# A change to a kernel

A Trainium2 kernel in Tile. Each change is traced through the code before it is run; then its result is given, and at the end why.

## The inputs

The reference program's inputs, by name, type and shape:

~~~text
x: float32 [16, 128, 256]
ctx_2048: float32 [16, 128, 256]
L0_attn_Wq: float32 [256, 2048]
L0_attn_bq: float32 [2048]
L0_attn_Wcmp: float32 [256, 1]
L0_attn_bcmp: float32 [1]
L0_attn_Wk: float32 [256, 128]
L0_attn_bk: float32 [128]
L0_attn_Wv: float32 [256, 128]
L0_attn_bv: float32 [128]
L0_attn_Wlk: float32 [256, 2048]
L0_attn_blk: float32 [2048]
L0_attn_Wlv: float32 [256, 2048]
L0_attn_blv: float32 [2048]
L0_attn_qn_w: float32 [128]
L0_attn_kn_w: float32 [128]
L0_attn_Wo: float32 [2048, 256]
L0_attn_bo: float32 [256]
L0_xattn_Wq: float32 [256, 256]
L0_xattn_bq: float32 [256]
L0_xattn_Wkv: float32 [256, 512]
L0_xattn_bkv: float32 [512]
L0_xattn_Wp: float32 [256, 256]
L0_xattn_bp: float32 [256]
L0_ffn_w_gate_up: float32 [2048, 256]
L0_ffn_w_down: float32 [256, 1024]
L1_attn_Wq: float32 [256, 256]
L1_attn_Wk: float32 [256, 256]
L1_attn_Wv: float32 [256, 256]
L1_attn_Wo: float32 [256, 256]
L1_xattn_context_lens: int32 [1]
L1_xattn_Wq: float32 [256, 256]
L1_xattn_bq: float32 [256]
L1_xattn_gq: float32 [256]
L1_xattn_Wk: float32 [256, 256]
L1_xattn_bk: float32 [256]
L1_xattn_gk: float32 [256]
L1_xattn_Wv: float32 [256, 256]
L1_xattn_bv: float32 [256]
L1_xattn_Wk_img: float32 [256, 256]
L1_xattn_bk_img: float32 [256]
L1_xattn_gk_img: float32 [256]
L1_xattn_Wv_img: float32 [256, 256]
L1_xattn_bv_img: float32 [256]
L1_xattn_Wo: float32 [256, 256]
L1_xattn_bo: float32 [256]
L1_ffn_gate_w: float32 [16, 256]
L1_ffn_w1: float32 [16, 352, 256]
L1_ffn_w2: float32 [16, 256, 176]
L1_ffn_shared_w1: float32 [704, 256]
L1_ffn_shared_w2: float32 [256, 352]
~~~

## The kernel

This version passes the check below. Parts that the changes do not touch are left out, as marked.

~~~python
import math
from contextlib import ExitStack
import numpy as np
import concourse.bass as bass
import concourse.tile as tile
from concourse import mybir
from concourse._compat import with_exitstack
from concourse.masks import make_identity
F32 = mybir.dt.float32
BF16 = mybir.dt.bfloat16
U8 = mybir.dt.uint8
U16 = mybir.dt.uint16
AF = mybir.ActivationFunctionType
ALU = mybir.AluOpType
AX = mybir.AxisListType
PSUM = bass.MemoryType.PSUM
P = 128
HID = 256
NB = 16
NT = NB * P
NG = 4
G = 512
NEG = -1e30
ROUND = 12582912.0
def bc(ap, axis, n):
    a = ap.unsqueeze(axis)
    shape = list(a.shape)
    shape[axis] = n
    return a.to_broadcast(shape)
@with_exitstack
def decoder(ctx: ExitStack, tc: tile.TileContext, w: dict, out: bass.AP):
    nc = tc.nc
    const = ctx.enter_context(tc.tile_pool(name="const", bufs=1))
    stat = ctx.enter_context(tc.tile_pool(name="stat", bufs=4))
    def exp_tables():
        nc.scalar.preload_act_table_set("natural_log_exp_and_others")
    exp_tables()
    xT = [const.tile([P, 2, G], F32, name=f"xT{g}") for g in range(NG)]
    xs = [const.tile([P, HID], F32, name=f"x{t}") for t in range(NB)]
# ... lines 40 to 42 left out
    ctxT_dram = w["ctxT"].rearrange("(k p) n -> p k n", p=P)
    def xTt(t, k):
        return xT[t // 4][:, k, (t % 4) * P : (t % 4 + 1) * P]
    ident = const.tile([P, P], F32, name="ident")
    make_identity(nc, ident)
    ident16 = const.tile([P, P], BF16, name="ident16")
    nc.vector.tensor_copy(ident16, ident)
    eps5 = const.tile([P, 1], F32, name="eps5")
    nc.gpsimd.memset(eps5, 1e-5)
    eps6 = const.tile([P, 1], F32, name="eps6")
    nc.gpsimd.memset(eps6, 1e-6)
    def load_w(pool, name, engine=None):
        ap = w[name]
        k, n = ap.shape[0] // P, ap.shape[1]
        t = pool.tile([P, k, n], F32, name=f"w_{name}")
        (engine or nc.sync).dma_start(out=t, in_=ap.rearrange("(k p) n -> p k n", p=P))
        return t
    def load_row(pool, ap, name, tag=None, bufs=None):
        n = ap.shape[0]
        kw = {} if tag is None else {"tag": tag, "bufs": bufs}
        t = pool.tile([P, n], F32, name=name, **kw)
        nc.gpsimd.dma_start(out=t, in_=ap.partition_broadcast(P))
        return t
    def rsqrt(dst, src, scale, eps):
        nc.scalar.activation(dst, src, AF.Ln, bias=eps, scale=scale)
        nc.scalar.activation(dst, dst, AF.Exp, scale=-0.5)
    def norm(g, last=False):
        mv = stat.tile([P, 4, 2], F32, tag="ln_mv", name="ln_mv")
        for i in range(4):
            st = stat.tile([P, 6], F32, tag="ln_st", name="ln_st")
            nc.vector.bn_stats(out=st, in_=xs[4 * g + i])
            nc.vector.bn_aggr(out=mv[:, i, :], in_=st)
        rstd = stat.tile([P, 4], F32, tag="ln_rstd", name="ln_rstd")
        rsqrt(rstd, mv[:, :, 1], 1.0, eps5)
        for i in range(4):
            t = 4 * g + i
            nc.vector.tensor_scalar(
                xs[t], xs[t], mv[:, i, 0:1], rstd[:, i : i + 1], ALU.subtract, ALU.mult
            )
            if last:
                nc.sync.dma_start(out=out[t * P : (t + 1) * P, :], in_=xs[t])
    def norm_T(g, k, psum, tag):
        pt = psum.tile([P, 4, P], F32, tag=tag, name="ln_pt")
        for i in range(4):
            nc.tensor.transpose(pt[:, i, :], xs[4 * g + i][:, k * P : (k + 1) * P], ident)
        nc.scalar.copy(xT[g][:, k, :], pt.rearrange("p a b -> p (a b)"))
    def layernorm(g, psum, tag, last=False):
        norm(g, last)
        if not last:
            for k in range(2):
                norm_T(g, k, psum, tag)
    def split3(a, parts):
        for n, part in enumerate(parts):
            nc.vector.tensor_copy(part, a)
            if n < 2:
                nc.vector.tensor_tensor(a, a, part, ALU.subtract)
    NH, D = 16, 128
    NC4 = P // 4
    NK = NC4 + P
    with ExitStack() as ph:
        pool = ph.enter_context(tc.tile_pool(name="l0a", bufs=1))
        wk = ph.enter_context(tc.tile_pool(name="l0a_k", bufs=2))
        ps = ph.enter_context(tc.tile_pool(name="l0a_ps", bufs=2, space=PSUM))
        wcmp = pool.tile([P, 2, 1], F32, name="wcmp")
        nc.sync.dma_start(out=wcmp, in_=w["L0_attn_Wcmp"].rearrange("(k p) n -> p k n", p=P))
        rope_t = pool.tile([P, 4, 32], F32, name="rope_t")
# ... lines 109 to 114 left out
        wts, bias = {}, {}
        for hg in range(4):
            cols = slice(hg * G, (hg + 1) * G)
            for nm in ("Wlk", "Wq", "Wlv"):
                t = wts[nm, hg] = pool.tile([P, 2, G], F32, name=f"{nm}_{hg}")
# ... lines 120 to 127 left out
            t = wts["Wo", hg] = pool.tile([P, 4, HID], F32, name=f"Wo_{hg}")
            nc.sync.dma_start(out=t, in_=w["L0_attn_Wo"][cols, :].rearrange("(h p) n -> p h n", p=P))
        blv = pool.tile([P, NH], F32, name="blv")
# ... lines 131 to 134 left out
        mask = pool.tile([P, 2, NK], BF16, name="mask")
# ... lines 136 to 147 left out
        gains = pool.tile([P, 64], F32, name="gains")
        nc.vector.tensor_tensor(gains, qn[:, 64:128], kn[:, 64:128], ALU.mult)
        def rope_tables(gain, at, scale, name):
            a = pool.tile([P, 2, 32], F32, name=f"{name}_a")
            b = pool.tile([P, 2, 32], F32, name=f"{name}_b")
            cos, sin = rope_t[:, at, :], rope_t[:, at + 1, :]
            for o, s, wt, k in (
                (a[:, 0, :], cos, gain[:, 0:32], scale),
                (a[:, 1, :], sin, gain[:, 0:32], scale),
                (b[:, 0, :], sin, gain[:, 32:64], -scale),
                (b[:, 1, :], cos, gain[:, 32:64], scale),
            ):
                nc.vector.scalar_tensor_tensor(o, s, k, wt, ALU.mult, ALU.mult)
            return a, b
# ... lines 162 to 165 left out
        def rope(dst, y, tables):
            a, b = tables
            nh = y.shape[1]
            ta = wk.tile([P, 4, 2, 32], F32, tag="rope_a", name="rope_a")
            tb = wk.tile([P, 4, 2, 32], F32, tag="rope_b", name="rope_b")
# ... lines 171 to 179 left out
        entT = pool.tile([P, 2, NB * NC4], F32, name="entT")
        ckT = pool.tile([P, NB * NC4], F32, name="ckT")
        wcmp_b = pool.tile([P, 2, P], F32, name="wcmp_b")
        nc.vector.tensor_copy(wcmp_b, wcmp.to_broadcast([P, 2, P]))
        cvz = [pool.tile([P, 4, D], F32, name=f"cvz{n}") for n in range(3)]
        for t in cvz:
            nc.gpsimd.memset(t, 0.0)
        def entries(g):
            pl = ps.tile([P, NC4 * 4, 4], F32, tag="proj", name="pl")
# ... lines 189 to 192 left out
            lg = wk.tile([P, P, 4], F32, tag="big0", name="lg", bufs=1)
            nc.vector.tensor_scalar(lg, pl, bcmp, None, ALU.add)
            mx = wk.tile([P, P], F32, tag="mx0", name="mx0", bufs=1)
# ... lines 196 to 201 left out
            for k in range(2):
                we = wk.tile([P, P, 4], F32, tag="big1", name="we", bufs=1)
                nc.gpsimd.tensor_tensor(we, lg, xT[g][:, k, :].rearrange("p (c r) -> p c r", r=4), ALU.mult)
                nc.vector.tensor_reduce(entT[:, k, g * P : (g + 1) * P], we, AX.X, ALU.add)
        def entry_keys(g):
            pk = ps.tile([P, D], F32, tag="proj", name="pk")
# ... lines 208 to 211 left out
            ck = wk.tile([P, 1, D], F32, tag="ck", name="ck", bufs=1)
            nc.vector.tensor_tensor(ck[:, 0, :], pk, bk_c, ALU.add)
            sq = wk.tile([P, D], F32, tag="cksq", name="cksq", bufs=1)
            ss = stat.tile([P, 1], F32, tag="ckss", name="ckss")
            nc.scalar.activation(sq, ck[:, 0, :], AF.Square, accum_out=ss)
            rs = stat.tile([P, 1], F32, tag="ckrs", name="ckrs")
# ... lines 218 to 222 left out
        def entry_keysT(g, ck):
            pt = ps.tile([P, P], F32, tag="tp", name="pt0")
            nc.tensor.transpose(pt, ck[:, 0, :], ident)
            nc.scalar.copy(ckT[:, g * P : (g + 1) * P], pt)
        def entry_values(b):
            pv = ps.tile([P, D], F32, tag="tp", name="pv0")
            for k in range(2):
                ent = wk.tile([P, 4, NC4], F32, tag="ent", name="ent")
                nc.gpsimd.tensor_copy(ent, bc(entT[:, k, b * NC4 : (b + 1) * NC4], 1, 4))
                nc.tensor.matmul(
                    pv, lhsT=ent.rearrange("p a b -> p (a b)"), rhs=wv_c[:, k, :], start=k == 0, stop=k == 1
                )
            for h in range(4):
                r = slice(NC4 * h, NC4 * h + NC4)
                nc.vector.tensor_tensor(cvz[b % 3][r, h, :], pv[r], bv_c[r], ALU.add)
        def project(b, hg, nm):
            pp = ps.tile([P, 4, D], F32, tag="proj", name="proj")
            for k in range(2):
                nc.tensor.matmul(
                    pp.rearrange("p h d -> p (h d)"), lhsT=xTt(b, k), rhs=wts[nm, hg][:, k, :], start=k == 0, stop=k == 1
                )
            return pp
        def normed(b, hg, st, nm, bn, n):
            pp = project(b, hg, nm)
            t = st[nm] = wk.tile([P, 4, D], F32, tag=f"raw_{nm}", name=f"raw_{nm}")
            nc.vector.tensor_tensor(t, pp, bias[bn, hg].rearrange("p (h d) -> p h d", h=4), ALU.add)
            sq = wk.tile([P, 4, D], F32, tag="sq", name="sq")
            nc.scalar.activation(sq, t, AF.Square)
            nc.vector.tensor_reduce(st["ss"][:, n, :], sq, AX.X, ALU.add)
            rope(t, t, (rope_k, rope_q)[n])
            if n == 0:
                nc.gpsimd.tensor_tensor(t[:, :, 64:128], t[:, :, 64:128], bc(gains, 1, 4), ALU.mult)
        def norms(st):
            rs = st["rs"] = stat.tile([P, 2, 4], F32, tag="rms_rs", name="rms_rs")
            rsqrt(rs, st["ss"], 1.0 / D, eps6)
            nc.gpsimd.tensor_tensor(st["Wlk"], st["Wlk"], bc(rs[:, 0, :], 2, D), ALU.mult)
        def values(b, hg, st):
            pp = project(b, hg, "Wlv")
            t = st["Wlv"] = wk.tile([P, 4, D], F32, tag="raw_Wlv", name="raw_Wlv", bufs=3)
            nc.scalar.copy(t, pp)
        def transposed(b, st):
            kT = st["kT"] = wk.tile([P, 4, NK], F32, tag="kT", name="kT")
            nc.gpsimd.tensor_copy(kT[:, :, 0:NC4], bc(ckT[:, b * NC4 : (b + 1) * NC4], 1, 4))
            qT = st["qT"] = wk.tile([P, 4, P], F32, tag="qT", name="qT")
            for nm, dst in (("Wlk", kT[:, :, NC4:NK]), ("Wq", qT)):
                pt = ps.tile([P, 4, P], F32, tag="tp", name="tp_qk")
                for h in range(4):
                    nc.tensor.transpose(pt[:, h, :], st[nm][:, h, :], ident)
                nc.scalar.copy(dst, pt)
        def scores(st):
            sc = ps.tile([P, 2, G], F32, tag="sc", name="sc", bufs=1)
# ... lines 274 to 288 left out
            cs = wk.tile([P, 4, NC4], F32, tag="csc", name="csc")
# ... lines 290 to 292 left out
            nm = stat.tile([P, 4], F32, tag="lm", name="lm")
# ... lines 294 to 297 left out
            sums = stat.tile([P, 2, 4], F32, tag="sums", name="sums")
            pls = st["pls"] = wk.tile([P, 4, P], F32, tag="pls", name="pls")
# ... lines 300 to 308 left out
            t8 = stat.tile([P, 4, 8], F32, tag="t8", name="t8")
            rep = wk.tile([P, 4, NC4], F32, tag="crep", name="crep")
# ... lines 311 to 315 left out
            m = stat.tile([P, 4], F32, tag="cm", name="cm")
# ... lines 317 to 319 left out
            pcs = st["pcs"] = wk.tile([P, 4, NC4], F32, tag="pcs", name="pcs")
# ... lines 321 to 326 left out
        def weightsT(st):
            pt = ps.tile([P, 4, P], F32, tag="tp", name="tp_p")
            for h in range(4):
                nc.tensor.transpose(pt[:, h, :], st["pls"][:, h, :], ident)
            st["plT"] = wk.tile([P, 4, P], F32, tag="plT", name="plT")
            nc.scalar.copy(st["plT"], pt)
            pt = ps.tile([P, P], F32, tag="tp", name="tp_c")
            nc.tensor.transpose(pt, st["pcs"].rearrange("p h c -> p (h c)"), ident)
            st["pcT"] = wk.tile([P, P], F32, tag="pcT", name="pcT")
            nc.vector.tensor_copy(st["pcT"], pt)
        def contexts(b, st):
            pm = ps.tile([P, 4, P], F32, tag="pm", name="pm", bufs=1)
            for h in range(4):
                nc.tensor.matmul(pm[:, h, :], lhsT=st["Wlv"][:, h, :], rhs=st["plT"][:, h, :], start=True, stop=False)
                nc.tensor.matmul(pm[:, h, :], lhsT=cvz[b % 3][:, h, :], rhs=st["pcT"], start=False, stop=True)
            st["mT"] = wk.tile([P, 4, P], F32, tag="mT", name="mT")
            nc.scalar.activation(st["mT"], pm, AF.Copy, scale=0.5)
        outs = {}
        def output(b, hg, st):
            if hg == 0:
                outs[b] = ps.tile([P, HID], F32, tag="po", name="po", bufs=1)
# ... lines 348 to 357 left out
        def output_bias():
            pb = ps.tile([P, HID], F32, tag="po", name="pb", bufs=1)
            for h in range(NH):
                rep = wk.tile([P, P], F32, tag="blv_b", name="blv_b")
                nc.gpsimd.tensor_copy(rep, blv[:, h : h + 1].to_broadcast([P, P]))
                nc.tensor.matmul(pb, lhsT=rep, rhs=wts["Wo", h // 4][:, h % 4, :], start=h == 0, stop=h == NH - 1)
            nc.vector.scalar_tensor_tensor(bo, pb, 0.5, bo, ALU.mult, ALU.add)
            for t in range(NB):
                nc.gpsimd.tensor_tensor(xs[t], xs[t], bo, ALU.add)
        steps = [(b, hg) for b in range(NB) for hg in range(4)]
        states, cks = {}, {}
        def at(n):
            return (*steps[n], states[n]) if 0 <= n < len(steps) else None
        with tc.manual_schedule(engines={mybir.EngineType.PE}):
            entries(0)
            for n in range(len(steps) + 6):
                if n < len(steps):
                    states[n] = {"ss": stat.tile([P, 2, 4], F32, tag="rms_ss", name="rms_ss")}
# ... lines 376 to 412 left out
    with ExitStack() as ph:
        pool = ph.enter_context(tc.tile_pool(name="l0x", bufs=1))
        kT = pool.tile([P, 8, NT], BF16, name="kT")
        vq = pool.tile([P, NB, HID], BF16, name="vq")
        sv = pool.tile([P, 2], F32, name="sv")
# ... lines 418 to 421 left out
        rows3 = [pool.tile([P, 16, 64], BF16, name=f"rows3_{i}") for i in range(4)]
        for t in rows3:
            nc.gpsimd.memset(t, 0.0)
        qz = [pool.tile([P, 2, 8, P], BF16, name=f"qz{i}") for i in range(4)]
        for t in qz:
            nc.gpsimd.memset(t, 0.0)
        def quantised(wk, lhsT, weights, bias, scale, psum, tag):
            pq = psum.tile([P, 16, 16], F32, tag=tag, name="pq")
# ... lines 430 to 433 left out
            a = wk.tile([P, 16, 16], F32, tag="qa", name="qa", bufs=2)
            nc.vector.tensor_tensor(a, pq, bias.rearrange("p (h d) -> p h d", h=16), ALU.add)
            s = stat.tile([P, 16], F32, tag="qs", name="qs")
            nc.vector.tensor_reduce(s, a, AX.X, ALU.max, apply_absolute_value=True)
            nc.vector.tensor_scalar(s, s, scale / 127.0, 1e-8, ALU.mult, ALU.max)
            r = stat.tile([P, 16], F32, tag="qr", name="qr")
# ... lines 440 to 444 left out
        def transposed3(rows, psum, tag):
            pt = psum.tile([P, 8, P], BF16, tag=tag, name="pt3")
            for i in range(8):
                nc.tensor.transpose(pt[:, i, :], rows[:, 2 * i : 2 * i + 2, :].rearrange("p h d -> p (h d)"), ident16)
            return pt
        def query_rows(t, wk, psum, tag):
            a, s = quantised(wk, lambda k: xTt(t, k), wq, bq, 0.25, psum, tag)
            rows = rows3[2 + t % 2]
            nc.vector.tensor_scalar(
                rows[:, :, 0:48].rearrange("p h (r d) -> p h r d", r=3), bc(a, 2, 3), ROUND, ROUND, ALU.add, ALU.subtract
            )
            return rows, s
        def query_cols(t, rows, psum, tag):
            pt = transposed3(rows, psum, tag)
            for hh in range(2):
                half = slice(64 * hh, 64 * hh + 64)
                nc.scalar.copy(qz[t % 4][half, hh], pt[half])
            return qz[t % 4]
        qs = {}
        with tc.tile_pool(name="l0x_1", bufs=1) as p1, tc.tile_pool(name="l0x_p0", bufs=2, space=PSUM) as ps0:
            ctxT = p1.tile([P, 2, NT], F32, name="ctxT")
# ... lines 466 to 469 left out
            bv = p1.tile([P, 2], F32, name="bv_x")
            nc.gpsimd.dma_start(out=bv, in_=w["L0_xattn_bv2"])
            vT = p1.tile([P, 2, NT], F32, name="vT")
            vqT = p1.tile([P, 2, NT], BF16, name="vqT")
            for c in range(2):
                for g in range(NG):
                    pv = ps0.tile([P, G], F32, tag="pv", name="pv")
# ... lines 477 to 487 left out
            rv = stat.tile([P, 2], F32, tag="rv", name="rv")
# ... lines 489 to 492 left out
            for t4 in range(NG):
                pt = ps0.tile([P, 4, 2, P], BF16, tag="pt3", name="ptv")
# ... lines 495 to 518 left out
        wp4 = pool.tile([P, 4, HID], F32, name="wp4")
# ... lines 520 to 523 left out
        ln255 = pool.tile([P, 1], F32, name="ln255")
        nc.gpsimd.memset(ln255, math.log(255.0))
        wk = ph.enter_context(tc.tile_pool(name="l0x_k", bufs=2))
        ps = ph.enter_context(tc.tile_pool(name="l0x_ps", bufs=1, space=PSUM))
        groups = {}
        def group(gp):
            ssum = stat.tile([P, 2, 16], F32, tag="ssum", name="ssum", bufs=3)
            ot = wk.tile([P, 2, 2, 2 * P], F32, tag="ot", name="ot")
            groups[gp] = (None, ssum, ot)
        def scores(gp, i, u, half, hh, st):
            qT, sq = qs[2 * gp + u]
            s = ps.tile([P, 2, G], F32, tag="s", name="s", bufs=3)
# ... lines 536 to 547 left out
        def exponent(st):
            nm = stat.tile([P, 2], F32, tag="snm", name="snm")
            nc.vector.tensor_reduce(nm, st["mx"], AX.X, ALU.max, negate=True)
            st["nm"] = stat.tile([P, 2], F32, tag="snl", name="snl")
            nc.scalar.activation(st["nm"], nm, AF.Identity, bias=ln255)
        def weights8(gp, i, u, hh, st):
            a = wk.tile([P, 2 * G], U16, tag="a", name="a", bufs=5)
            nc.scalar.activation(
                a.bitcast(U8),
                st["e"][hh].rearrange("p a b -> p (a b)"),
                AF.Exp,
                bias=st["nm"][:, hh : hh + 1],
                accum_out=groups[gp][1][:, u, 2 * i + hh : 2 * i + hh + 1],
            )
            at = wk.tile([P, 8, P], U16, tag="at", name="at", bufs=4)
            nc.sync.dma_start_transpose(out=at, in_=a)
            st["at"].append(at)
        def spread(u, hh, st, aT):
            nc.gpsimd.tensor_copy(
                aT[:, :, hh, u * P : (u + 1) * P].rearrange("p (b j) q -> p b j q", j=2),
                st["at"][hh].bitcast(U8).rearrange("p b (q j) -> p b j q", j=2),
            )
        def context(i, chunks, aT, o):
            c = i // 4
            for n in chunks:
                nc.tensor.matmul(
                    o.rearrange("p a b -> p (a b)"),
                    lhsT=vq[:, n, c * P : (c + 1) * P],
                    rhs=aT[:, n].rearrange("p a b -> p (a b)"),
                    start=n == 0,
                    stop=n == NB - 1,
                )
        def sums(gp):
            _, ssum, ot = groups[gp]
            r = stat.tile([P, 2, 16], F32, tag="or", name="or")
            nc.vector.reciprocal(r, ssum)
            rbs = []
            for u in range(2):
                rb = wk.tile([P, 16, 16], F32, tag="rb", name="rb")
                nc.vector.tensor_copy(rb, bc(r[:, u, :], 2, 16))
                rbs.append(rb)
            groups[gp] = (rbs, ssum, ot)
        def divide(gp, u):
            rbs, _, ot = groups[gp]
            pt = ps.tile([P, 2, P], F32, tag="misc", name="pt_r")
            for c in range(2):
                nc.tensor.transpose(pt[:, c, :], rbs[u][:, 8 * c : 8 * c + 8, :].rearrange("p h d -> p (h d)"), ident)
            own = ot[:, :, :, u * P : (u + 1) * P]
            nc.vector.tensor_tensor(own, own, bc(pt, 2, 2), ALU.mult)
        def output(gp, u):
            ot, t = groups[gp][2], 2 * gp + u
            py = ps.tile([P, HID], F32, tag="misc", name="py")
            for c in range(4):
                nc.tensor.matmul(
                    py, lhsT=ot[:, c // 2, c % 2, u * P : (u + 1) * P], rhs=wp4[:, c, :], start=c == 0, stop=c == 3
                )
            nc.vector.tensor_tensor(xs[t], xs[t], py, ALU.add)
        steps = [(gp, i, u) for gp in range(NB // 2) for i in range(8) for u in range(2)]
        states, aTs, os = {}, {}, {}
        turns = {(7, 0): (0, 3), (7, 1): (3, 6), (8, 0): (6, 8), (8, 1): (8, 11), (9, 0): (11, 13), (9, 1): (13, 16)}
        with tc.manual_schedule(engines={mybir.EngineType.PE}):
            rows = {}
            for n in range(len(steps) + 12):
                now = steps[n] if n < len(steps) else None
                if now is not None:
                    if n % 16 == 0:
                        group(n // 16)
                    states[n] = {
                        "e": [wk.tile([P, 2, 2 * G], F32, tag="e", name="e", bufs=4) for _ in range(2)],
                        "mx": stat.tile([P, 2, 2], F32, tag="smx", name="smx"),
                        "at": [],
                    }
                for part in range(2):
                    for hh in range(2):
# ... lines 622 to 625 left out
                        if 0 <= q < len(steps) and turn in turns:
                            gp, i, _ = steps[q]
                            if turn == (7, 0):
                                os[gp, i] = ps.tile([P, 2, 2 * P], F32, tag="o", name="o")
# ... lines 630 to 639 left out
                    if 0 <= n - 2 < len(steps):
                        gp, i, u = steps[n - 2]
                        if part == 0 and u == 0:
                            aTs[gp, i] = wk.tile([P, NB, 2, 2 * P], BF16, tag="aT", name="aT")
# ... lines 644 to 664 left out
    with ExitStack() as ph:
        pool = ph.enter_context(tc.tile_pool(name="l0f", bufs=1))
        wk = ph.enter_context(tc.tile_pool(name="l0f_k", bufs=2))
        ps = ph.enter_context(tc.tile_pool(name="l0f_ps", bufs=2, space=PSUM))
        wgu = load_w(pool, "L0_ffn_gu")
        wd = load_w(pool, "L0_ffn_d")
        NI = 1024 // P
        with tc.manual_schedule(engines={mybir.EngineType.Activation}):
            for g in range(NG):
                hT = []
                for i in range(NI):
                    pgu = []
                    for n, tag in enumerate(("gate", "up")):
                        pp = ps.tile([P, G], F32, tag=tag, name=tag)
# ... lines 679 to 682 left out
                    h = wk.tile([P, G], F32, tag="h", name="h", bufs=NI + 4)
# ... lines 684 to 686 left out
                for i4 in range(4):
                    t = 4 * g + i4
                    py = ps.tile([P, HID], F32, tag="py", name="py")
                    for i in range(NI):
                        nc.tensor.matmul(
                            py, lhsT=hT[i][:, i4 * P : (i4 + 1) * P], rhs=wd[:, i, :], start=i == 0, stop=i == NI - 1
                        )
                    nc.vector.tensor_tensor(xs[t], xs[t], py, ALU.add)
            exp_tables()
            for g in range(NG):
                layernorm(g, ps, "py")
    def own_rows(pool, rows, name):
        d = rows // 4
        m = pool.tile([P, 4], F32, name=name)
        nc.gpsimd.memset(m, 1.0)
        for at in range(0, P, rows):
            for base, step, cm in ((0, -d, 1), (d - 1, d, -1)):
                nc.gpsimd.affine_select(
                    out=m[at : at + rows],
                    in_=m[at : at + rows],
                    compare_op=ALU.is_ge,
                    fill=0.0,
                    base=base,
                    pattern=[[step, 4]],
                    channel_multiplier=cm,
                )
        return m
    def places(pool, d, name):
        n = 32 // d
        m = pool.tile([P, HID // d, n, d], F32, name=name)
        nc.gpsimd.memset(m, 0.0)
        by_place = m.rearrange("p (c r j) q d -> p c r j q d", r=n, j=4)
        for r in range(n):
            for c in range(2):
                nc.gpsimd.memset(by_place[:, c, r, :, r, :], 1.0)
        return m
    def placed(v, own, d, dst):
        nc.gpsimd.tensor_tensor(dst, bc(v.rearrange("p (h d) -> p h d", d=d), 2, 32 // d), own, ALU.mult)
    def masked_keys(wk, kT, own):
        kz = wk.tile([P, 4, P], F32, tag="kz", name="kz", bufs=4)
        nc.gpsimd.tensor_tensor(kz, bc(kT, 1, 4), bc(own, 2, P), ALU.mult)
        return kz
    def attend_scores(wk, psum, qT, kz, blocks, mask):
        sc = psum.tile([P, 2, 4, P], F32, tag="sc", name="sc", bufs=2)
        if mask is not None:
            for b in range(2):
                nc.tensor.matmul(
                    sc[:, b].rearrange("p j k -> p (j k)"), lhsT=ident16, rhs=mask, start=True, stop=False
                )
        for b, r in enumerate(blocks):
            nc.tensor.matmul(
                sc[:, b].rearrange("p j k -> p (j k)"),
                lhsT=qT[r],
                rhs=kz[r].rearrange("p j k -> p (j k)"),
                start=mask is None,
                stop=True,
            )
        sc = sc.rearrange("p b j k -> p (b j) k")
        mx = stat.tile([P, 8], F32, tag="amx", name="amx")
        nc.vector.tensor_reduce(mx, sc, AX.X, ALU.max)
        pr = wk.tile([P, 8, P], F32, tag="pr", name="pr", bufs=4)
        nc.vector.tensor_tensor(pr, sc, bc(mx, 2, P), ALU.subtract)
        nc.scalar.activation(pr, pr, AF.Exp)
        return pr
    def attend_transpose(wk, psum, pr):
        prT = wk.tile([P, 8, P], F32, tag="prT", name="prT", bufs=4)
        for b in range(2):
            pt = psum.tile([P, 4, P], F32, tag="tp", name="tp", bufs=2)
            for j in range(4):
                nc.tensor.transpose(pt[:, j, :], pr[:, 4 * b + j, :], ident)
            nc.scalar.copy(prT[:, 4 * b : 4 * b + 4, :], pt)
        return prT
    def attend_context(prTs, v, ones, o, head):
        n = v.shape[2]
        for i in range(2):
            for r in range(n):
                for j in range(4):
                    nc.tensor.matmul(
                        o[32 * j : 32 * j + 32, i, :],
                        lhsT=(v[:, head + 4 * r + j] if i == 0 else ones[:, 4 * r]).rearrange("p q d -> p (q d)"),
                        rhs=prTs[r // 2][:, 4 * (r % 2) + j, :],
                        start=r == 0,
                        stop=r == n - 1,
                    )
    def attend_divide(wk, o):
        rs = wk.tile([P, P], F32, tag="ors", name="ors", bufs=2)
        nc.vector.reciprocal(rs, o[:, 1, :])
        oT = wk.tile([P, P], F32, tag="oT", name="oT", bufs=4)
        nc.vector.tensor_tensor(oT, o[:, 0, :], rs, ALU.mult)
        return oT
    def attend_weights(pool, name, d):
        n = 32 // d
        t = pool.tile([P, 2, HID], F32, name=f"z_{name}")
        src = w[name].rearrange("(c r j d) n -> r j d c n", c=2, r=n, j=4)
        for j in range(4):
            for r in range(n):
                at = 32 * j + r * d
                nc.sync.dma_start(out=t[at : at + d], in_=src[r, j])
        return t
    def attend_output(psum, t, oTs, wz):
        py = psum.tile([P, HID], F32, tag="misc", name="py", bufs=1)
        for c, oT in enumerate(oTs):
            nc.tensor.matmul(py, lhsT=oT, rhs=wz[:, c, :], start=c == 0, stop=c == 1)
        nc.vector.tensor_tensor(xs[t], xs[t], py, ALU.add)
    with ExitStack() as ph:
        pool = ph.enter_context(tc.tile_pool(name="l1a", bufs=1))
        wk = ph.enter_context(tc.tile_pool(name="l1a_k", bufs=2))
        ps = ph.enter_context(tc.tile_pool(name="l1a_ps", bufs=1, space=PSUM))
# ... lines 795 to 797 left out
        wz = attend_weights(pool, "L1_attn_WoT", D1)
        own1 = own_rows(pool, 32, "own1")
        ones1 = places(pool, D1, "ones1")
        causal = pool.tile([P, 4, P], BF16, name="causal")
        nc.gpsimd.memset(causal, 0.0)
        nc.gpsimd.affine_select(
            out=causal, in_=causal, compare_op=ALU.is_ge, fill=NEG, base=0, pattern=[[0, 4], [-1, P]], channel_multiplier=1
        )
        o2 = ps.tile([P, 2, 2, P], F32, name="o2")
        vs, qkT = {}, {}
        def project_a(g, n, c):
            pp = ps.tile([P, G], F32, tag="misc", name="proj")
            for k in range(2):
                nc.tensor.matmul(
                    pp, lhsT=wqk[n][:, k, c * P : (c + 1) * P], rhs=xT[g][:, k, :], start=k == 0, stop=k == 1
                )
            t = qkT[g, n, c] = wk.tile([P, G], F32, tag=f"qkT{n}{c}", name=f"qkT{n}{c}")
            nc.scalar.activation(t, pp, AF.Copy, scale=1.0 / math.sqrt(D1) if n == 0 else 1.0)
        def values_a(t):
            pp = ps.tile([P, HID], F32, tag="misc", name="proj_v")
            for k in range(2):
                nc.tensor.matmul(pp, lhsT=xTt(t, k), rhs=wv[:, k, :], start=k == 0, stop=k == 1)
            v = wk.tile([P, HID], F32, tag="v", name="v")
            nc.scalar.copy(v, pp)
            vs[t] = wk.tile([P, HID // D1, 4, D1], F32, tag="vz", name="vz", bufs=3)
            placed(v, ones1, D1, vs[t])
        steps = [(t, c, e) for t in range(NB) for c in range(2) for e in range(2)]
        kzs, prs, prTs, oTs = {}, {}, {}, {}
# ... lines 826 to 858 left out
    with ExitStack() as ph:
        pool = ph.enter_context(tc.tile_pool(name="l1x", bufs=1))
        wk = ph.enter_context(tc.tile_pool(name="l1x_k", bufs=2))
        ps = ph.enter_context(tc.tile_pool(name="l1x_ps", bufs=1, space=PSUM))
        D2 = 16
        wx = [load_w(pool, f"L1_xattn_{nm}") for nm in ("Wq", "Wk_img")]
        rows = [
            [load_row(pool, w[f"L1_xattn_{nm}"], f"r_{nm}") for nm in pair] for pair in (("bq", "gq"), ("bk_img", "gk_img"))
        ]
        nc.vector.tensor_scalar_mul(rows[0][1], rows[0][1], 0.25)
        wv = load_w(pool, "L1_xattn_Wv_img")
        wz = attend_weights(pool, "L1_xattn_Wo", D2)
        own2 = own_rows(pool, 64, "own2")
        ones2 = places(pool, D2, "ones2")
# ... lines 873 to 876 left out
        o2 = ps.tile([P, 2, 2, P], F32, name="o2")
        ctx, flat, cols, kzs, vs = {}, {}, {}, {}, {}
        def lhs(t, n):
            if n == 0:
                return lambda k: xTt(t, k)
            return lambda k: ctx[t][:, k, :]
        def load_ctx(t):
            ctx[t] = wk.tile([P, 2, P], F32, tag="ctxT", name="ctxT", bufs=4)
            nc.sync.dma_start(out=ctx[t], in_=ctxT_dram[:, :, t * P : (t + 1) * P])
        def normed(t, n):
            bias, gain = rows[n]
            pp = ps.tile([P, HID], F32, tag="misc", name="proj")
            for k in range(2):
                nc.tensor.matmul(pp, lhsT=lhs(t, n)(k), rhs=wx[n][:, k, :], start=k == 0, stop=k == 1)
            a = flat[t, n] = wk.tile([P, HID], F32, tag=f"na{n}", name=f"na{n}", bufs=3)
            nc.vector.tensor_tensor(a, pp, bias, ALU.add)
            sq = wk.tile([P, HID], F32, tag="nsq", name="nsq")
            ss = stat.tile([P, 1], F32, tag="nss", name="nss")
            nc.scalar.activation(sq, a, AF.Square, accum_out=ss)
            rs = stat.tile([P, 1], F32, tag="nrs", name="nrs")
            rsqrt(rs, ss, 1.0 / HID, eps6)
            nc.vector.scalar_tensor_tensor(a, a, rs, gain, ALU.mult, ALU.mult)
        def normedT(t, n):
            a = flat.pop((t, n))
            pt = ps.tile([P, 2, P], F32, tag="tp", name="pt_n", bufs=2)
            for c in range(2):
                nc.tensor.transpose(pt[:, c, :], a[:, c * P : (c + 1) * P], ident)
            aT = cols[t, n] = wk.tile([P, 2, P], F32, tag=f"aT{n}", name=f"aT{n}", bufs=3)
            nc.scalar.copy(aT, pt)
            if n == 1:
                for c in range(2):
                    kzs[t, c] = masked_keys(wk, aT[:, c, :], own2)
        def values_x(t):
            pp = ps.tile([P, HID], F32, tag="misc", name="proj_v")
            for k in range(2):
                nc.tensor.matmul(pp, lhsT=ctx[t][:, k, :], rhs=wv[:, k, :], start=k == 0, stop=k == 1)
            v = wk.tile([P, HID], F32, tag="v", name="v")
            nc.vector.tensor_tensor(v, pp, bv, ALU.add)
            vs[t] = wk.tile([P, HID // D2, 2, D2], F32, tag="vz", name="vz", bufs=5)
            placed(v, ones2, D2, vs[t])
        steps = [(t, c) for t in range(NB) for c in range(2)]
        prs, prTs, oTs = {}, {}, {}
        for t in range(2):
            load_ctx(t)
        with tc.manual_schedule(engines={mybir.EngineType.PE}):
# ... lines 922 to 928 left out
            for n in range(len(steps) + 14):
                if n < len(steps):
                    t, c = steps[n]
                    if c == 0 and t + 2 < NB:
                        load_ctx(t + 2)
                    blocks = [slice(64 * b, 64 * b + 64) for b in range(2)]
                    prs[n] = attend_scores(wk, ps, cols[t, 0][:, c, :], kzs.pop((t, c)), blocks, None)
                if 0 <= n - 3 < len(steps):
                    t, c = steps[n - 3]
                    attend_context([prTs.pop(n - 3)], vs[t], ones2, o2[:, c], 8 * c)
                    oTs[t, c] = attend_divide(wk, o2[:, c])
                if 0 <= n - 2 < len(steps):
                    prTs[n - 2] = attend_transpose(wk, ps, prs.pop(n - 2))
                t, r = n // 2, n % 2
                if r == 0:
                    if t + 1 < NB:
                        normedT(t + 1, 0)
                        normedT(t + 1, 1)
                    if t + 2 < NB:
                        normed(t + 2, 0)
                        normed(t + 2, 1)
                    if t >= 6 and (t - 6) % 4 == 0 and (t - 6) // 4 < NG:
                        norm_T((t - 6) // 4, 0, ps, "misc")
                        norm_T((t - 6) // 4, 1, ps, "misc")
                else:
                    if t + 2 < NB:
                        values_x(t + 2)
                    if 0 <= t - 2 < NB:
                        attend_output(ps, t - 2, [oTs.pop((t - 2, c)) for c in range(2)], wz)
                        if (t - 2) % 4 == 3:
                            norm((t - 2) // 4)
    with ExitStack() as ph:
        pool = ph.enter_context(tc.tile_pool(name="l1f", bufs=1))
        wk = ph.enter_context(tc.tile_pool(name="l1f_k", bufs=2))
        ps = ph.enter_context(tc.tile_pool(name="l1f_ps", bufs=2, space=PSUM))
        NE, IE, IS = 16, 176, 352
        NR = NE * IE
        NI = NR // P
        wr = load_w(pool, "L1_ffn_gate_wT")
        wg = load_w(pool, "L1_ffn_w1g")
        wu = load_w(pool, "L1_ffn_w1u")
        wsh = load_w(pool, "L1_ffn_shared_w1T")
        wd = load_w(pool, "L1_ffn_w2T")
        wsd = pool.tile([P, 3, HID], F32, name="wsd")
        nc.sync.dma_start(out=wsd[:, 0:2, :], in_=w["L1_ffn_shared_w2T"][0 : 2 * P].rearrange("(k p) n -> p k n", p=P))
        nc.sync.dma_start(out=wsd[0 : IS - 2 * P, 2, :], in_=w["L1_ffn_shared_w2T"][2 * P : IS])
        own = pool.tile([96, NR], BF16, name="own")
        nc.gpsimd.memset(own, 1.0)
        for part in range(3):
            o = own[32 * part : 32 * part + 32]
            for base, step, cm in ((0, 1, -IE), (IE - 1, -1, IE)):
                nc.gpsimd.affine_select(
                    out=o, in_=o, compare_op=ALU.is_ge, fill=0.0, base=base, pattern=[[step, NR]], channel_multiplier=cm
                )
        share = pool.tile([96, NT], BF16, name="share")
        cmb3 = [pool.tile([P, 3, 32], BF16, name=f"cmb3_{i}") for i in range(2)]
        for c in cmb3:
            nc.gpsimd.memset(c, 0.0)
        for t in range(NB):
            pl = ps.tile([P, NE], F32, tag="gate", name="pl")
            for k in range(2):
                nc.tensor.matmul(pl, lhsT=xTt(t, k), rhs=wr[:, k, :], start=k == 0, stop=k == 1)
            nm = stat.tile([P, 1], F32, tag="rnm", name="rnm")
            nc.vector.tensor_reduce(nm, pl, AX.X, ALU.max, negate=True)
            pr = wk.tile([P, NE + 2], F32, tag="pr", name="pr")
            nc.vector.memset(pr[:, NE:], -1.0)
            s = stat.tile([P, 1], F32, tag="rsum", name="rsum")
            nc.scalar.activation(pr[:, 0:NE], pl, AF.Exp, bias=nm, accum_out=s)
            nc.vector.reciprocal(s, s)
            nc.vector.tensor_scalar(pr[:, 0:NE], pr[:, 0:NE], s, None, ALU.mult)
            t8 = stat.tile([P, 8], F32, tag="rt8", name="rt8")
            nc.vector.max(out=t8, in_=pr)
            nc.vector.memset(t8[:, 6:8], -1.0)
            rep = wk.tile([P, NE + 2], F32, tag="rrep", name="rrep")
            nc.vector.match_replace(out=rep, in_to_replace=t8, in_values=pr, imm_value=-2.0)
            cmb = wk.tile([P, NE], F32, tag="cmb", name="cmb")
            nc.vector.scalar_tensor_tensor(cmb, rep[:, 0:NE], -1.5, pr[:, 0:NE], ALU.is_lt, ALU.mult)
            split3(cmb, [cmb3[t % 2][:, part, 0:NE] for part in range(3)])
            pt = ps.tile([96, P], BF16, tag="up", name="pt_r")
            nc.tensor.transpose(pt, cmb3[t % 2].rearrange("p a b -> p (a b)"), ident16)
            nc.vector.tensor_copy(share[:, t * P : (t + 1) * P], pt)
        def gated(g, rows, gate, up, spread=None):
            pgu = []
            for wt, tag in ((gate, "gate"), (up, "up")):
                pp = ps.tile([P, G], F32, tag=tag, name=tag)
                for k in range(2):
                    nc.tensor.matmul(pp[:rows], lhsT=wt[:, k, :], rhs=xT[g][:, k, :], start=k == 0, stop=k == 1)
                pgu.append(pp)
            h = wk.tile([P, G], F32, tag="h", name="h", bufs=NI + 3 + 3)
            nc.scalar.activation(h[:rows], pgu[0][:rows], AF.Silu)
            nc.vector.tensor_tensor(h[:rows], h[:rows], pgu[1][:rows], ALU.mult)
            if spread is not None:
                psh = ps.tile([P, G], F32, tag="share", name="psh")
                nc.tensor.matmul(psh, lhsT=spread, rhs=share[:, g * G : (g + 1) * G], start=True, stop=True)
                nc.vector.tensor_tensor(h, h, psh, ALU.mult)
            return h
        for g in range(NG):
            parts = []
            for i in range(3):
                at, rows = i * P, min(P, IS - i * P)
                h = gated(g, rows, wsh[:, :, at : at + rows], wsh[:, :, IS + at : IS + at + rows])
                parts.append((h, wsd[:rows, i, :], rows))
            for i in range(NI):
                at = slice(i * P, (i + 1) * P)
                parts.append((gated(g, P, wg[:, :, at], wu[:, :, at], own[:, at]), wd[:, i, :], P))
            for i4 in range(4):
                t = 4 * g + i4
                py = ps.tile([P, HID], F32, tag="py", name="py")
                for n, (h, wt, rows) in enumerate(parts):
                    nc.tensor.matmul(
                        py, lhsT=h[:rows, i4 * P : (i4 + 1) * P], rhs=wt, start=n == 0, stop=n == len(parts) - 1
                    )
                nc.vector.tensor_tensor(xs[t], xs[t], py, ALU.add)
            layernorm(g, ps, "py", last=True)
_NAMES = [
# ... lines 1044 to 1049 left out
def _rope_tables():
    inv = np.float32(1.0) / np.float32(10000.0) ** (np.arange(32, dtype=np.float32) * np.float32(2.0 / 64))
    tok = np.arange(P, dtype=np.float32)[:, None] * inv[None, :]
    end = (4 * (np.arange(P) % 32) + 3).astype(np.float32)[:, None] * inv[None, :]
    return np.stack([np.cos(tok), np.sin(tok), np.cos(end), np.sin(end)], axis=1).astype(np.float32)
def kernel(**inputs):
# ... lines 1056 to 1079 left out
    for n, v in arrays.items():
        v = np.ascontiguousarray(v)
        feed[f"in_{n}"] = v
        aps[n] = nc.dram_tensor(f"in_{n}", v.shape, mybir.dt.from_np(v.dtype), kind="ExternalInput").ap()
    out = nc.dram_tensor("out", (NT, HID), F32, kind="ExternalOutput").ap()
# ... lines 1085 to 1089 left out
~~~

## The check

Each version is built for the chip and then run in the instruction-level simulator with its race detector on. The run must end, and the outputs must be finite and agree with the reference within bounds. A version can fail by a data race, a semaphore race, a deadlock, NaN or inf, wrong values, a read of memory that it has not written, or a refusal by the build. The simulator fills memory that was never written with NaN and refuses most reads of bytes that still belong to an earlier tile. Tile gives a tile its slot at its first write; tiles of one tag take their slots in the order in which the code first writes them, while other ready work may be reordered; a deadlock over slots is found when the kernel is built.

## Change 1, to the kernel above

~~~diff
--- before.py
+++ after.py
@@ -695,6 +695,57 @@
             exp_tables()
             for g in range(NG):
                 layernorm(g, ps, "py")
+    NE, IE, IS = 16, 176, 352
+    NR = NE * IE
+    NI = NR // P
+    moe = ctx.enter_context(tc.tile_pool(name="l1f", bufs=1))
+    rk = ctx.enter_context(tc.tile_pool(name="l1r", bufs=2))
+    own = moe.tile([96, NR], BF16, name="own")
+    share = moe.tile([96, NT], BF16, name="share")
+    cmb3 = [moe.tile([P, 3, 32], BF16, name=f"cmb3_{i}") for i in range(2)]
+    moe_w = {}
+    def moe_load():
+        moe_w["r"] = load_w(moe, "L1_ffn_gate_wT")
+        moe_w["sh"] = load_w(moe, "L1_ffn_shared_w1T")
+        moe_w["g"] = load_w(moe, "L1_ffn_w1g")
+        moe_w["u"] = load_w(moe, "L1_ffn_w1u")
+        wsd = moe_w["sd"] = moe.tile([P, 3, HID], F32, name="wsd")
+        nc.sync.dma_start(out=wsd[:, 0:2, :], in_=w["L1_ffn_shared_w2T"][0 : 2 * P].rearrange("(k p) n -> p k n", p=P))
+        nc.sync.dma_start(out=wsd[0 : IS - 2 * P, 2, :], in_=w["L1_ffn_shared_w2T"][2 * P : IS])
+        moe_w["d"] = load_w(moe, "L1_ffn_w2T")
+        nc.gpsimd.memset(own, 1.0)
+        for part in range(3):
+            o = own[32 * part : 32 * part + 32]
+            for base, step, cm in ((0, 1, -IE), (IE - 1, -1, IE)):
+                nc.gpsimd.affine_select(
+                    out=o, in_=o, compare_op=ALU.is_ge, fill=0.0, base=base, pattern=[[step, NR]], channel_multiplier=cm
+                )
+        for c in cmb3:
+            nc.gpsimd.memset(c, 0.0)
+    def route(t, psum, tag):
+        pl = psum.tile([P, NE], F32, tag=tag, name="pl")
+        for k in range(2):
+            nc.tensor.matmul(pl, lhsT=xTt(t, k), rhs=moe_w["r"][:, k, :], start=k == 0, stop=k == 1)
+        nm = stat.tile([P, 1], F32, tag="rnm", name="rnm")
+        nc.vector.tensor_reduce(nm, pl, AX.X, ALU.max, negate=True)
+        pr = rk.tile([P, NE + 2], F32, tag="rpr", name="rpr")
+        nc.vector.memset(pr[:, NE:], -1.0)
+        s = stat.tile([P, 1], F32, tag="rsum", name="rsum")
+        nc.scalar.activation(pr[:, 0:NE], pl, AF.Exp, bias=nm, accum_out=s)
+        nc.vector.reciprocal(s, s)
+        nc.vector.tensor_scalar(pr[:, 0:NE], pr[:, 0:NE], s, None, ALU.mult)
+        t8 = stat.tile([P, 8], F32, tag="rt8", name="rt8")
+        nc.vector.max(out=t8, in_=pr)
+        nc.vector.memset(t8[:, 6:8], -1.0)
+        rep = rk.tile([P, NE + 2], F32, tag="rrep", name="rrep")
+        nc.vector.match_replace(out=rep, in_to_replace=t8, in_values=pr, imm_value=-2.0)
+        cmb = rk.tile([P, NE], F32, tag="cmb", name="cmb")
+        nc.vector.scalar_tensor_tensor(cmb, rep[:, 0:NE], -1.5, pr[:, 0:NE], ALU.is_lt, ALU.mult)
+        split3(cmb, [cmb3[t % 2][:, part, 0:NE] for part in range(3)])
+    def route_T(t, psum, tag):
+        pt = psum.tile([96, P], BF16, tag=tag, name="pt_r")
+        nc.tensor.transpose(pt, cmb3[t % 2].rearrange("p a b -> p (a b)"), ident16)
+        nc.vector.tensor_copy(share[:, t * P : (t + 1) * P], pt)
     def own_rows(pool, rows, name):
         d = rows // 4
         m = pool.tile([P, 4], F32, name=name)
@@ -744,7 +795,7 @@
         sc = sc.rearrange("p b j k -> p (b j) k")
         mx = stat.tile([P, 8], F32, tag="amx", name="amx")
         nc.vector.tensor_reduce(mx, sc, AX.X, ALU.max)
-        pr = wk.tile([P, 8, P], F32, tag="pr", name="pr", bufs=4)
+        pr = wk.tile([P, 8, P], F32, tag="pr", name="pr", bufs=3)
         nc.vector.tensor_tensor(pr, sc, bc(mx, 2, P), ALU.subtract)
         nc.scalar.activation(pr, pr, AF.Exp)
         return pr
@@ -804,6 +855,7 @@
             out=causal, in_=causal, compare_op=ALU.is_ge, fill=NEG, base=0, pattern=[[0, 4], [-1, P]], channel_multiplier=1
         )
         o2 = ps.tile([P, 2, 2, P], F32, name="o2")
+        moe_load()
         vs, qkT = {}, {}
         def project_a(g, n, c):
             pp = ps.tile([P, G], F32, tag="misc", name="proj")
@@ -933,80 +985,36 @@
                         load_ctx(t + 2)
                     blocks = [slice(64 * b, 64 * b + 64) for b in range(2)]
                     prs[n] = attend_scores(wk, ps, cols[t, 0][:, c, :], kzs.pop((t, c)), blocks, None)
+                t, r = n // 2, n % 2
+                if r == 0 and t + 2 < NB:
+                    normed(t + 2, 1)
+                if r == 1 and 0 <= t - 2 < NB:
+                    attend_output(ps, t - 2, [oTs.pop((t - 2, c)) for c in range(2)], wz)
+                    if (t - 2) % 4 == 3:
+                        norm((t - 2) // 4)
                 if 0 <= n - 3 < len(steps):
-                    t, c = steps[n - 3]
-                    attend_context([prTs.pop(n - 3)], vs[t], ones2, o2[:, c], 8 * c)
-                    oTs[t, c] = attend_divide(wk, o2[:, c])
+                    u, c = steps[n - 3]
+                    attend_context([prTs.pop(n - 3)], vs[u], ones2, o2[:, c], 8 * c)
+                    oTs[u, c] = attend_divide(wk, o2[:, c])
                 if 0 <= n - 2 < len(steps):
                     prTs[n - 2] = attend_transpose(wk, ps, prs.pop(n - 2))
-                t, r = n // 2, n % 2
-                if r == 0:
-                    if t + 1 < NB:
-                        normedT(t + 1, 0)
-                        normedT(t + 1, 1)
-                    if t + 2 < NB:
+                if r == 0 and t + 1 < NB:
+                    normedT(t + 1, 1)
+                    normedT(t + 1, 0)
+                if t + 2 < NB:
+                    if r == 0:
                         normed(t + 2, 0)
-                        normed(t + 2, 1)
-                    if t >= 6 and (t - 6) % 4 == 0 and (t - 6) // 4 < NG:
-                        norm_T((t - 6) // 4, 0, ps, "misc")
-                        norm_T((t - 6) // 4, 1, ps, "misc")
-                else:
-                    if t + 2 < NB:
+                    else:
                         values_x(t + 2)
-                    if 0 <= t - 2 < NB:
-                        attend_output(ps, t - 2, [oTs.pop((t - 2, c)) for c in range(2)], wz)
-                        if (t - 2) % 4 == 3:
-                            norm((t - 2) // 4)
+                if t >= 6 and (t - 6) % 4 == 0 and (t - 6) // 4 < NG - 1:
+                    norm_T((t - 6) // 4, r, ps, "misc")
+                if r == 0 and 0 <= t - 8 < 4:
+                    route(t - 8, ps, "misc")
+                if r == 0 and 0 <= t - 9 < 4:
+                    route_T(t - 9, ps, "misc")
     with ExitStack() as ph:
-        pool = ph.enter_context(tc.tile_pool(name="l1f", bufs=1))
         wk = ph.enter_context(tc.tile_pool(name="l1f_k", bufs=2))
         ps = ph.enter_context(tc.tile_pool(name="l1f_ps", bufs=2, space=PSUM))
-        NE, IE, IS = 16, 176, 352
-        NR = NE * IE
-        NI = NR // P
-        wr = load_w(pool, "L1_ffn_gate_wT")
-        wg = load_w(pool, "L1_ffn_w1g")
-        wu = load_w(pool, "L1_ffn_w1u")
-        wsh = load_w(pool, "L1_ffn_shared_w1T")
-        wd = load_w(pool, "L1_ffn_w2T")
-        wsd = pool.tile([P, 3, HID], F32, name="wsd")
-        nc.sync.dma_start(out=wsd[:, 0:2, :], in_=w["L1_ffn_shared_w2T"][0 : 2 * P].rearrange("(k p) n -> p k n", p=P))
-        nc.sync.dma_start(out=wsd[0 : IS - 2 * P, 2, :], in_=w["L1_ffn_shared_w2T"][2 * P : IS])
-        own = pool.tile([96, NR], BF16, name="own")
-        nc.gpsimd.memset(own, 1.0)
-        for part in range(3):
-            o = own[32 * part : 32 * part + 32]
-            for base, step, cm in ((0, 1, -IE), (IE - 1, -1, IE)):
-                nc.gpsimd.affine_select(
-                    out=o, in_=o, compare_op=ALU.is_ge, fill=0.0, base=base, pattern=[[step, NR]], channel_multiplier=cm
-                )
-        share = pool.tile([96, NT], BF16, name="share")
-        cmb3 = [pool.tile([P, 3, 32], BF16, name=f"cmb3_{i}") for i in range(2)]
-        for c in cmb3:
-            nc.gpsimd.memset(c, 0.0)
-        for t in range(NB):
-            pl = ps.tile([P, NE], F32, tag="gate", name="pl")
-            for k in range(2):
-                nc.tensor.matmul(pl, lhsT=xTt(t, k), rhs=wr[:, k, :], start=k == 0, stop=k == 1)
-            nm = stat.tile([P, 1], F32, tag="rnm", name="rnm")
-            nc.vector.tensor_reduce(nm, pl, AX.X, ALU.max, negate=True)
-            pr = wk.tile([P, NE + 2], F32, tag="pr", name="pr")
-            nc.vector.memset(pr[:, NE:], -1.0)
-            s = stat.tile([P, 1], F32, tag="rsum", name="rsum")
-            nc.scalar.activation(pr[:, 0:NE], pl, AF.Exp, bias=nm, accum_out=s)
-            nc.vector.reciprocal(s, s)
-            nc.vector.tensor_scalar(pr[:, 0:NE], pr[:, 0:NE], s, None, ALU.mult)
-            t8 = stat.tile([P, 8], F32, tag="rt8", name="rt8")
-            nc.vector.max(out=t8, in_=pr)
-            nc.vector.memset(t8[:, 6:8], -1.0)
-            rep = wk.tile([P, NE + 2], F32, tag="rrep", name="rrep")
-            nc.vector.match_replace(out=rep, in_to_replace=t8, in_values=pr, imm_value=-2.0)
-            cmb = wk.tile([P, NE], F32, tag="cmb", name="cmb")
-            nc.vector.scalar_tensor_tensor(cmb, rep[:, 0:NE], -1.5, pr[:, 0:NE], ALU.is_lt, ALU.mult)
-            split3(cmb, [cmb3[t % 2][:, part, 0:NE] for part in range(3)])
-            pt = ps.tile([96, P], BF16, tag="up", name="pt_r")
-            nc.tensor.transpose(pt, cmb3[t % 2].rearrange("p a b -> p (a b)"), ident16)
-            nc.vector.tensor_copy(share[:, t * P : (t + 1) * P], pt)
         def gated(g, rows, gate, up, spread=None):
             pgu = []
             for wt, tag in ((gate, "gate"), (up, "up")):
@@ -1026,11 +1034,18 @@
             parts = []
             for i in range(3):
                 at, rows = i * P, min(P, IS - i * P)
+                wsh = moe_w["sh"]
                 h = gated(g, rows, wsh[:, :, at : at + rows], wsh[:, :, IS + at : IS + at + rows])
-                parts.append((h, wsd[:rows, i, :], rows))
+                parts.append((h, moe_w["sd"][:rows, i, :], rows))
             for i in range(NI):
                 at = slice(i * P, (i + 1) * P)
-                parts.append((gated(g, P, wg[:, :, at], wu[:, :, at], own[:, at]), wd[:, i, :], P))
+                parts.append((gated(g, P, moe_w["g"][:, :, at], moe_w["u"][:, :, at], own[:, at]), moe_w["d"][:, i, :], P))
+                if g == 0 and i == 1:
+                    for k in range(2):
+                        norm_T(NG - 1, k, ps, "py")
+                if g + 1 < NG and i % 4 == 3 and i // 4 < 4:
+                    route(4 * g + 4 + i // 4, ps, "py")
+                    route_T(4 * g + 4 + i // 4, ps, "py")
             for i4 in range(4):
                 t = 4 * g + i4
                 py = ps.tile([P, HID], F32, tag="py", name="py")
~~~

### Trace

1. Hunks in order.
 - After l0f: pool `moe` (SBUF, bufs=1) and `rk` (bufs=2) open on `ctx`, with `own`, `share`, `cmb3`, `moe_load`, `route` and `route_T`. The constants NE, IE, IS, NR and NI move up.
 - `attend_scores`: tag `pr` goes from 4 slots to 3.
 - l1a: `moe_load()` is called after `o2`.
 - l1x loop: `normed(t+2,1)` and `attend_output` move ahead of `attend_context`; `normedT` order is 1 then 0; `norm_T` is split by `r` and limited to groups 0 to 2; tiles 0 to 3 are routed through `misc`.
 - l1f: local weights and the routing loop go. `norm_T(3)` and routing of tiles 4 to 15 sit inside the expert loop, tag `py`.

2. Space, since 86 KB now lives through l1a and l1x.
 - `moe`: own 5632, share 4096, cmb3 384, gate 128, shared 5632, w1g 22528, w1u 22528, wsd 3072, w2 22528. Sum 86528.
 - `const`: xT 16384, xs 16384, ident 512, ident16 256, eps 64. Sum 33600.
 - `stat`, each printed tile rounded to 32 bytes: twenty tags at 128, t8 512, qs 256, qr 256, ssum 384, or 512. Sum 4480.
 - `rk`: 192 + 192 + 128 = 512.
 - l1x pool: wx 4096, rows 4096, wv 2048, bv about 1024, bo about 1024, wz 2048, own2 32, ones2 2048. Sum 16416.
 - l1x work: ctxT 4096, na 6144, nsq 2048, aT 6144, v 2048, vz 10240, kz 8192, pr 12288, prT 16384, ors 1024, oT 2048. Sum 70656.
 - Total 212192. The SBUF page of the Trainium skill gives about 208 KiB usable, about 212,800, so about 600 bytes remain. The fourth `pr` slot (4096) would not have fitted, so three is what makes room. Unprinted tiles could alter this margin; no overflow follows from the printed lines.

3. Space in l1a and l1f. For l1a: wqk 4096, wv 2048, wz 2048, ones1 4096, causal 1024, own1 32, then qkT 16384, v 2048, vz 12288, kz 8192, pr 12288, prT 16384, ors 1024, oT 2048. That is 84000, about 3 KB below l1x. In l1f, `h` takes 28 × 2048 = 57344, far below. Neither exceeds step 2.

4. Does `pr` with three slots block the ordered PE queue in l1x? Trip n writes `prs[n]` and later transposes `prs.pop(n - 2)`. At n=3 the new tile takes the slot of `prs[0]`, whose transposes were issued in trip 2. At n=31 it takes that of `prs[28]`, transposed in trip 30. Three live tiles suffice. In l1a the loop is in lines 826 to 858, which are left out; its transpose distance is not visible. A distance of two closes equally. This stays an open risk.

5. PSUM in l1x: o2 is 2048 bytes, one bank; `sc` two banks × 2 = 4; `tp` 2; `misc` 1. Eight. `pl` and `pt_r` fit one `misc` bank. In l1f the tags gate, up, share and py at two each make eight; `ln_pt` is exactly 2048 bytes. No growth.

6. Is `oTs` filled before the earlier `attend_output`? At n=2t+1 it pops (t-2,0) and (t-2,1), steps 2t-4 and 2t-3. `attend_context` handled step n-3, so step 2t-3 was divided at trip 2t. First use n=5: steps 0 and 1, done at trips 3 and 4. Last use n=35: steps 30 and 31, done at 33 and 34. All precede it, and at most three `oT` tiles are live against four slots.

7. The variable `t`: contexts now use `u`, so `t = n // 2` survives for the later conditions. The comprehension's `c` is local. `vs[u]` at n=3 is tile 0. With `values_x(t+2)` at trip 2t+1, the fifth slot belongs to tile t-3, whose last context ran at trip 2t-2. Closed.

8. `kz` and projections. At even n the scores pop (t,0), (t,1) remains, and `normedT(t+1,1)` makes two, within four slots. `normed(t+2,1)` reads `ctx[t+2]`, loaded at this trip's start for n=0 through 26. At n=0 it creates `flat[2,1]`, and `normedT(1,·)` takes tile 1 from the prologue, whose lines 922 to 928 are unchanged but left out. `na1` holds tiles t+1 and t+2, two of three slots.

9. Can `misc`, a single bank, lock up? Each holder ends in a DVE or ScalarE read depending only on finished PE work: proj into `tensor_tensor`, py into xs, ln_pt into `scalar.copy`, pl into the maximum and Exp, pt_r into `tensor_copy`. PE's later waits need no later PE instruction: at t=9, `route_T(0)` needs `cmb3[0]`, produced from `route(0)` at t=8. No cycle.

10. Is xT overwritten too early? `norm(0)` is at n=11, `norm_T(0,0)` at n=12, `norm_T(0,1)` at n=13. Group 0 queries ended with tile 3 at n=2. Group 1 is replaced at n=20, 21, group 2 at n=28, 29, while query tile 15 was projected at n=26 from xT[3]. xT[3] is written only in l1f. `norm(3)` at n=35 precedes that. `route(0)` at n=16 reads both halves of the new xT[0].

11. `cmb3` alternation: t=9 writes `cmb3[1]` then transposes `cmb3[0]`; t=10 writes `cmb3[0]` after that transpose; t=12 transposes tile 3. Columns 16 to 31 of each part were zeroed by `moe_load`, and `split3` writes only 0:16. Thus the 96 transposed rows are all written, and share columns 0 to 511 exist before l1f.

12. l1f timing. g=0 uses xT[0] and share 0:512. At i=1 `norm_T(3)` fills xT[3] from xs[12..15], before any expert output is added to them. At i=3, 7, 11, 15 tiles 4 to 7 are routed, reading xT[1]. g=1 routes 8 to 11, g=2 routes 12 to 15 from xT[3]. Each share group precedes its reader, and g=3 routes nothing. `parts` holds 25 `h` tiles against 28 slots.

13. Names and engines. `ctx` is rebound to a dict in l1x, but `moe` and `rk` entered before that. `own` and NI are not rebound afterwards; the other `own` names are local. Pool memsets and affine_selects touch SBUF only, transposes keep bf16 into bf16 PSUM, and `own`, `share` both start at partition 0 with 96 rows. Silu and Exp now alternate more in l1f; the ScalarE page says a compiler pass places a table load before every activation needing one, so this costs time only.

14. Weighing: no printed place fails. The leading risks are the narrow space margin and the l1a distance for three `pr` slots. The riskiest new access is the share read in g=0, closed by `route_T(t - 9, ps, "misc")` for tiles 0 to 3. The forecast is a pass.

Verdict before the run: it passes the check (chance of passing: 83 in 100).

### Result

The version passed the check. It also gave the right result on a Trainium2 chip.

## Why change 1 passed

A near version was refused by the build:

~~~text
ValueError: Not enough space for pool "l1a_k" with 73 kb per partition, max_allocated=0 in MemoryType.SB. There was 72.625 kb per partition left
  Pool allocated at kernel.py:844
  line 1101, in kernel: decoder(tc, aps, out)
~~~

From that version to this one:

~~~diff
--- before.py
+++ after.py
@@ -796,5 +796,5 @@
         mx = stat.tile([P, 8], F32, tag="amx", name="amx")
         nc.vector.tensor_reduce(mx, sc, AX.X, ALU.max)
-        pr = wk.tile([P, 8, P], F32, tag="pr", name="pr", bufs=4)
+        pr = wk.tile([P, 8, P], F32, tag="pr", name="pr", bufs=3)
         nc.vector.tensor_tensor(pr, sc, bc(mx, 2, P), ALU.subtract)
         nc.scalar.activation(pr, pr, AF.Exp)
~~~

The change is most exposed on SBUF space. `moe` and `rk` are opened on the outer `ctx`, so the expert weights stay allocated through l1a and l1x. The line that keeps this legal is `pr = wk.tile([P, 8, P], F32, tag="pr", name="pr", bufs=3)`.

Per partition, the l1a work pool is qkT 16384, v 2048, vz 12288, kz 8192, prT 16384, ors 1024 and oT 2048, plus `pr` at 4096 a slot. Four slots give 74752 bytes, the message's 73 kb; three give 70656, or 69 kb, against 72.625 kb left. The near version differs only in that slot, so the message ties to it directly.

The same slot matters in l1x, where the tiles leave about 600 of the about 212,800 bytes usable (about 208 KiB on the skill's SBUF page). That l1x would also overflow with four is likely, not run.

The deciding rule, in the message, is that a pool must fit what is left. Three slots also suffice in order: l1x transposes with `prs.pop(n - 2)`, so when trip n takes a slot again, the transposes of step n - 3 are already issued ahead on PE. The moved `attend_output` runs at trip 2t+1, after both divisions of tile t-2, done at trips 2t-1 and 2t.

The trace in hindsight. The forecast was right. Step 2 decided it: its figures, less the 13344 bytes of step 3's l1a pool tiles, give about 74,300 bytes left for the l1a work pool, and the message's 72.625 kb is 74368. Step 3's l1a work tiles sum to 70656, exactly 4096 under the refused 73 kb. Step 4 rested on the left-out l1a loop, and step 8 on the left-out prologue. The pass settles that three `pr` slots cause no build deadlock in l1a, that unprinted tiles do not use up the margin, and that the prologue supplies what the loop reads.

To carry over. When weights are hoisted into a pool that outlives several phases, add up every overlapped phase's pools in bytes, and check that any tag given fewer slots still covers the distance from its write to its last read.
